# A change to a kernel

A Trainium2 kernel in Tile for eight cores. Each change is traced through the code before it is run; then its result is given, and at the end why.

## The inputs

From the reference program:

~~~python
kernel_name = 'mk_flamingo_gated_d1_seqx_r4_226f30'
~~~

The reference program's inputs, by name, type and shape, before any split over the cores:

~~~text
x: bfloat16 [4, 512, 256]
ctx_1024: bfloat16 [4, 512, 256]
fside_BxSx3_0: bfloat16 [4, 512, 3]
g_xattn: bfloat16 [1]
g_ffn: bfloat16 [1]
L0_xattn_Wq: bfloat16 [256, 256]
L0_xattn_bq: bfloat16 [256]
L0_xattn_Wk: bfloat16 [256, 256]
L0_xattn_bk: bfloat16 [256]
L0_xattn_Wv: bfloat16 [256, 256]
L0_xattn_bv: bfloat16 [256]
L0_xattn_Wo: bfloat16 [256, 256]
L0_xattn_bo: bfloat16 [256]
L0_xattn_dist_emb: bfloat16 [33, 16]
L0_ffn_gate_w: bfloat16 [16, 256]
L0_ffn_w1: bfloat16 [16, 256, 128]
L0_ffn_w3: bfloat16 [16, 256, 128]
L0_ffn_w2: bfloat16 [16, 128, 256]
~~~

## The kernel

This version passes the check below. Parts that the changes do not touch are left out, as marked.

~~~python
import concourse.bass as bass
import concourse.tile as tile
from concourse import mybir
from concourse.masks import make_identity
BF = mybir.dt.bfloat16
F32 = mybir.dt.float32
ACT = mybir.ActivationFunctionType
OP = mybir.AluOpType
AXL = mybir.AxisListType
I32 = mybir.dt.int32
U16 = mybir.dt.uint16
ET = mybir.EngineType
AX = ("core_a", "core_b")
TBASE = 2178
BINS = [(5.0 * b / 32) ** 2 for b in range(33)]
def input_shard_spec():
    return {
        "x": (AX, "hbm", None),
        "ctx_1024": (AX, None, None),
        "fside_BxSx3_0": (AX, None, None),
    }
def kernel(tc, ins, outs):
    nc = tc.nc
    x_d, ctx_d, pos_d = ins["x"][0], ins["ctx_1024"][0], ins["fside_BxSx3_0"][0]
    emb_d = ins["L0_xattn_dist_emb"]
    out_d = outs[0]
    PE, V, S, G = nc.tensor, nc.vector, nc.scalar, nc.gpsimd
    with tc.sbuf_pool(name="c", bufs=1) as cp, \
         tc.sbuf_pool(name="w", bufs=2) as wk, \
         tc.psum_pool(name="big", bufs=2) as pb, \
         tc.psum_pool(name="sml", bufs=2) as ps, \
         tc.psum_pool(name="acc", bufs=2) as pa, \
         tc.manual_schedule():
        def T(shape, dt=BF, name=None):
            return cp.tile(shape, dt, name=name)
        def PS(dt=F32, name="p"):
            return ps.tile([128, 512], dt, tag="s", name=name)
        def PA(dt=F32, name="p"):
            return pa.tile([128, 512], dt, tag="a", name=name)
        xt = T([128, 2, 256], name="xt")
        cx = T([128, 4, 256], name="cx")
        wts = {n: T([128, 2, 256], name=n) for n in ("Wq", "Wk", "Wv", "Wo")}
        bcol = {n: T([128, 2], name=n) for n in ("bk", "bq", "bv")}
        bo = T([1, 256], name="bo")
        em = T([128, 33, 16], name="em")
        posk = T([128, 4, 3], name="posk")
        gts = T([128, 2], name="gts")
        gw = T([16, 256], name="gw")
        w1 = T([128, 16, 2, 128], name="w1")
        w3 = T([128, 16, 2, 128], name="w3")
        w2 = T([128, 16, 256], name="w2")
        def ldw(eng, n):
            eng.dma_start(out=wts[n][:], in_=ins["L0_xattn_" + n].rearrange("(o p) n -> p o n", p=128))
        nc.scalar.dma_start(out=xt[:], in_=x_d.rearrange("(t p) d -> p t d", p=128))
        ldw(nc.scalar, "Wk")
        pid = nc.sync.partition_id()
        half = pid % 2
        cv = ctx_d.rearrange("(t p) d -> p t d", p=128)
        nc.sync.dma_start(out=cx[:, 0:2], in_=cv[:, bass.ds(half * 2, 2)])
        ldw(nc.sync, "Wq")
        nc.sync.dma_start(out=cx[:, 2:4], in_=cv[:, bass.ds(2 - half * 2, 2)])
        pv = pos_d.rearrange("(t p) c -> p t c", p=128)
        nc.sync.dma_start(out=posk[:, 0:2], in_=pv[:, bass.ds(half * 2, 2)])
        nc.sync.dma_start(out=posk[:, 2:4], in_=pv[:, bass.ds(2 - half * 2, 2)])
        ldw(nc.sync, "Wv")
        ldw(nc.sync, "Wo")
        nc.sync.dma_start(out=gts[:, 0:1], in_=ins["g_xattn"][:].partition_broadcast(128))
        nc.sync.dma_start(out=gts[:, 1:2], in_=ins["g_ffn"][:].partition_broadcast(128))
        nc.sync.dma_start(out=bo[:], in_=ins["L0_xattn_bo"].rearrange("(o p) -> o p", o=1))
        nc.sync.dma_start(out=gw[:], in_=ins["L0_ffn_gate_w"][:, :])
        for c in range(2):
            e = slice(c * 8, c * 8 + 8)
            nc.sync.dma_start(out=w1[:, e], in_=ins["L0_ffn_w1"][e].rearrange("e (p o) i -> p e o i", o=2))
            nc.sync.dma_start(out=w3[:, e], in_=ins["L0_ffn_w3"][e].rearrange("e (p o) i -> p e o i", o=2))
            nc.sync.dma_start(out=w2[:, e], in_=ins["L0_ffn_w2"][e].rearrange("e i h -> i e h"))
        wz = T([128, 256], name="wz")
        V.memset(wz[:], 0.0)
        ones = T([1, 128], name="ones")
        V.memset(ones[:], 1.0)
        mhalf = T([128, 2], F32, name="mhalf")
        V.memset(mhalf[:], -0.5)
        idf = T([128, 128], F32, name="idf")
        make_identity(nc, idf[:])
        idb = T([128, 128], name="idb")
        V.tensor_copy(idb[:], idf[:])
        VA = T([128, 4, 16, 17], name="VA")
        G.memset(VA[:, :, :, 16:17], 1.0)
        hmask = T([128, 4], F32, name="hmask")
        V.tensor_reduce(hmask[:], idf[:].rearrange("p (c h d) -> p h c d", c=2, d=16), AXL.XY, OP.add)
        M4 = T([128, 4, 128], name="M4")
        hm8 = T([128, 8], F32, name="hm8")
        V.tensor_reduce(hm8[:], idf[:].rearrange("p (h d) -> p h d", d=16), AXL.X, OP.add)
        emT = T([128, 16, 33], name="emT")
        for n in ("bk", "bq", "bv"):
            nc.gpsimd.dma_start(out=bcol[n][:], in_=ins["L0_xattn_" + n].rearrange("(o p) -> p o", p=128))
        nc.gpsimd.dma_start(out=em[:], in_=emb_d[:, :].partition_broadcast(128))
        G.tensor_copy(M4[:], hmask[:].unsqueeze(2).to_broadcast([128, 4, 128]))
        atw = T([1, 1], F32, name="atw")
        S.activation(atw[:], ones[0:1, 0:1], ACT.Exp)
        warm = pb.tile([128, 2, 512], F32, tag="b", name="warm")
        def heat(n, dst=None):
            for _ in range(n):
                PE.matmul(warm[:, 0, 0:256] if dst is None else dst, wz[:, 0:128], wz[:], start=True, stop=True)
        heat(16)
        st = T([128, 2, 6], F32, name="st")
        mv1 = T([128, 2, 2], F32, name="mv1")
        rs1 = T([128, 2], F32, name="rs1")
        def ln1(t):
            V.bn_stats(st[:, t, :], xt[:, t, :])
            V.bn_aggr(mv1[:, t, :], st[:, t, :])
            V.tensor_scalar(rs1[:, t:t + 1], mv1[:, t, 1:2], 1e-5, None, OP.add)
            G.tensor_tensor(rs1[:, t:t + 1], rs1[:, t:t + 1], mhalf[:, 0:1], OP.pow)
        ln1(0)
# ... lines 114 to 116 left out
        G.memset(pk9[:, :, 6:9], 1.0)
        G.memset(pq9[:, :, 3:6], 1.0)
        thr = T([128, 34], F32, name="thr")
        G.iota(thr[:], [[1, 34]], base=0, channel_multiplier=0, allow_small_or_imprecise_dtypes=True)
        G.tensor_tensor(thr[:], thr[:], thr[:], OP.mult)
        G.tensor_scalar(thr[:], thr[:], 25.0 / 1024, None, OP.mult)
        G.memset(thr[:, 33:34], 3e38)
        sx = T([128, 2, 2, 16], F32, name="sx")
        G.memset(sx[:], -60.0)
        VAg = T([128, 2, 16, 17], name="VAg")
        G.memset(VAg[:], 1.0)
        gl = T([128, 6], F32, name="gl")
        G.memset(gl[:], 0.0)
        oneb = T([128, 1], name="oneb")
        G.memset(oneb[:], 1.0)
        onec = T([128, 1], F32, name="onec")
        G.memset(onec[:], 1.0)
        psq = T([128, 4, 3], F32, name="psq")
        n2 = T([128, 4], F32, name="n2")
        def pos_rows():
            G.tensor_tensor(psq[:], posk[:, :, 0:3], posk[:, :, 0:3], OP.mult)
            G.tensor_tensor(n2[:], psq[:, :, 0], psq[:, :, 1], OP.add)
            G.tensor_tensor(n2[:], n2[:], psq[:, :, 2], OP.add)
            G.tensor_scalar(n2[:], n2[:], 1.0 - 2.0 ** -18, None, OP.mult)
            G.tensor_copy(pk9[:, :, 0:3], posk[:, :, 0:3])
            G.tensor_scalar(pq9[:, :, 0:3], posk[:, 0:2, 0:3], -2.0, None, OP.mult)
            for i in range(3):
                G.tensor_copy(pk9[:, :, 3 + i], n2[:])
                if i < 2:
                    G.tensor_tensor(n2[:], n2[:], pk9[:, :, 3 + i], OP.subtract)
            G.tensor_copy(pq9[:, :, 6:9], pk9[:, 0:2, 3:6])
        pos_rows()
        xh = T([128, 2, 256], name="xh")
        cT = T([128, 2, 512], name="cT")
        KT = T([128, 2, 512], name="KT")
        xT = T([128, 2, 256], name="xT")
        qs = T([128, 2, 256], name="qs")
        Qe = T([128, 2, 4, 256], name="Qe")
        bqf = T([128, 2], F32, name="bqf")
        tpc, kps, tpxs, qps, vps = {}, {}, {}, {}, {}
        def ctx_T_pe(hb):
            tp = tpc[hb] = PS(BF, "tpc") if hb == 0 else PA(BF, "tpc")
            for o in range(2):
                for k in range(2):
                    PE.transpose(tp[:, o * 256 + k * 128:o * 256 + (k + 1) * 128],
                                 cx[:, hb * 2 + k, o * 128:(o + 1) * 128], idb[:])
        def ctx_T_ev(hb):
            (V.tensor_copy if hb == 0 else S.copy)(cT[:, :, hb * 256:(hb + 1) * 256], tpc[hb][:].rearrange("p (o k) -> p o k", o=2))
        def k_pe(hb):
            kp = kps[hb] = PA(F32, "kp") if hb == 0 else PS(F32, "kp")
            for f in range(2):
                for o in range(2):
                    PE.matmul(kp[:, f * 256:(f + 1) * 256], wts["Wk"][:, o, f * 128:(f + 1) * 128],
                              cT[:, o, hb * 256:(hb + 1) * 256],
                              start=(f == 0 and o == 0), stop=(o == 1), skip_group_check=True)
        def k_ev(hb):
            ks = slice(hb * 256, (hb + 1) * 256)
            for f in range(2):
                src = kps[hb][:, f * 256:(f + 1) * 256]
                if hb == 0:
                    S.activation(KT[:, f, ks], src, ACT.Identity, bias=bcol["bk"][:, f:f + 1])
                else:
                    V.tensor_scalar(KT[:, f, ks], src, bkf[:, f:f + 1], None, OP.add)
        def xh_dve(t):
            V.tensor_scalar(xh[:, t, :], xt[:, t, :], mv1[:, t, 0:1], rs1[:, t:t + 1], OP.subtract, OP.mult)
        def x_T_pe(t):
            tp = tpxs[t] = PS(BF, "tpx")
            for o in range(2):
                PE.transpose(tp[:, o * 128:(o + 1) * 128], xh[:, t, o * 128:(o + 1) * 128], idb[:])
        def x_T_ev(t):
            V.tensor_copy(xT[:, :, t * 128:(t + 1) * 128], tpxs[t][:, 0:256].rearrange("p (o q) -> p o q", o=2))
        def q_pe(t):
            qp = qps[t] = PS(F32, "qp")
            for f in range(2):
                for o in range(2):
                    PE.matmul(qp[:, f * 128:(f + 1) * 128], wts["Wq"][:, o, f * 128:(f + 1) * 128],
                              xT[:, o, t * 128:(t + 1) * 128],
                              start=(f == 0 and o == 0), stop=(o == 1), skip_group_check=True)
        def q_ev(t, f):
            q = slice(t * 128, (t + 1) * 128)
            V.tensor_scalar(qs[:, f, q], qps[t][:, f * 128:(f + 1) * 128], bqf[:, f:f + 1], 0.25, OP.add, OP.mult)
            (G if t else V).tensor_tensor(Qe[:, f, :, q], qs[:, f, q].unsqueeze(1).to_broadcast([128, 4, 128]), M4[:], OP.mult)
        def v_pe(kb):
            vp = vps[kb] = PS(F32, "vp")
            for o in range(2):
                PE.matmul(vp[:, 0:256], cT[:, o, kb * 128:(kb + 1) * 128], wts["Wv"][:, o, :], start=(o == 0), stop=(o == 1))
        def v_ev(kb):
            V.tensor_copy(VA[:, kb, :, 0:16], vps[kb][:, 0:256].rearrange("p (h d) -> p h d", d=16))
        xh_dve(0)
# ... lines 206 to 208 left out
        x_T_ev(0)
        bkf = T([128, 2], F32, name="bkf")
        V.tensor_copy(bqf[:], bcol["bq"][:])
        f0 = T([128, 16], F32, name="f0")
        f0b = T([128, 16], name="f0b")
        Fd = T([128, 16, 128], name="Fd")
        k_pe(0)
        k_ev(0)
        q_pe(0)
        q_ev(0, 0)
        xh_dve(1)
        ctx_T_pe(1)
        heat(5)
        pT = T([9, 6, 128], name="pT")
        cand = [T([128, 2, 2, 128], name="cand%d" % i) for i in range(2)]
        cnt = T([128, 2, 2], F32, name="cnt")
        ncand = T([1, 2], F32, name="ncand")
        ncandi = T([1, 3], I32, name="ncandi")
        nps = {}
        def near_T():
            tp = ps.tile([128, 1024], BF, tag="s", name="tpn")
            for i in range(6):
                src = pk9[:, i, :] if i < 4 else pq9[:, i - 4, :]
                PE.transpose(tp[0:9, i * 128:(i + 1) * 128], src, idb[:])
            V.tensor_copy(pT[:].rearrange("p a q -> p (a q)"), tp[0:9, 0:768])
        def near_d2(i):
            np_ = nps[i] = PS(F32, "nd")
            for k in range(2):
                PE.matmul(np_[:, k * 256:(k + 1) * 256], pT[:, i * 2 + k, :], pT[:, 4:6, :].rearrange("p a q -> p (a q)"),
                          start=(k == 0), stop=True, skip_group_check=True)
        def near_c(i):
            for qb in range(2):
                V.tensor_scalar(cand[i][:, :, qb, :], nps[i][:].rearrange("p (k a q) -> p k a q", k=2, a=2)[:, :, qb, :],
                                25.0, None, OP.is_lt, OP.add, accum_out=cnt[:, i, qb:qb + 1])
        def near_n():
            tp = PS(F32, "nn")
            PE.matmul(tp[0:1, 0:4], onec[:], cnt[:].rearrange("p i a -> p (i a)"), start=True, stop=True)
            V.tensor_copy(ncand[:], tp[0:1, 0:2])
            V.scalar_tensor_tensor(ncand[:], ncand[:], -128.0, tp[0:1, 2:4], OP.add, OP.add)
            V.tensor_scalar(ncandi[:, 0:2], ncand[:], 0.0, None, OP.max)
            V.scalar_tensor_tensor(ncandi[:, 2:3], ncand[:, 0:1], 0.0, ncand[:, 1:2], OP.max, OP.add)
        ex2 = T([128, 2, 2, 16], F32, name="ex2")
        def near_self():
            for qb in range(2):
                G.tensor_tensor(cand[0][:, qb, qb, :], cand[0][:, qb, qb, :], idb[:], OP.subtract)
            G.tensor_copy(emT[:], em[:].rearrange("p b h -> p h b"))
        def near_fix(qb):
            q = slice(qb * 128, (qb + 1) * 128)
            W = lambda shape, dt, name: wk.tile(shape, dt, name=name, bufs=1)
            gp = PS(F32, "gp")
            cs = [cand[kb // 2][:, kb % 2, qb, :] for kb in range(4)]
            for kb in range(4):
                PE.matmul(gp[:, 256:259], cs[kb], posk[:, kb, :], start=(kb == 0), stop=(kb == 3), skip_group_check=True)
                PE.matmul(gp[:, 259:260], cs[kb], oneb[:], start=False, stop=(kb == 3), skip_group_check=True)
            kg = PS(F32, "kg")
            for kb in range(4):
                for o in range(2):
                    PE.matmul(kg[:, o * 128:(o + 1) * 128], cx[:, kb, o * 128:(o + 1) * 128], cs[kb],
                              start=(kb == 0 and o == 0), stop=(kb == 3), skip_group_check=True)
            pg = W([128, 4], F32, "pg")
            V.tensor_copy(pg[:], gp[:, 256:260])
            cg = W([128, 2, 128], BF, "cg")
            V.tensor_copy(cg[:].rearrange("p o q -> p (o q)"), kg[:, 0:256])
            far = W([128, 1], F32, "far")
            G.tensor_scalar(far[:], pg[:, 3:4], 0.5, 1e30, OP.is_lt, OP.mult)
            df = W([128, 3], F32, "df")
            G.tensor_tensor(df[:], pg[:, 0:3], posk[:, qb, 0:3], OP.subtract)
            G.tensor_tensor(df[:], df[:], df[:], OP.mult)
            G.tensor_tensor(far[:], far[:], df[:, 0:1], OP.add)
            G.tensor_tensor(far[:], far[:], df[:, 1:2], OP.add)
            G.tensor_tensor(far[:], far[:], df[:, 2:3], OP.add)
            ge = W([128, 34], F32, "ge")
            G.tensor_scalar(ge[:], thr[:], far[:], None, OP.is_le)
            oh = W([128, 33], BF, "oh")
            G.tensor_tensor(oh[:], ge[:, 0:33], ge[:, 1:34], OP.subtract)
            G.tensor_scalar(gl[:, 4 + qb:5 + qb], pg[:, 3:4], 1.5, -1000.0, OP.is_gt, OP.mult)
            hot(0, 4)
            kq = PS(F32, "kq")
            for f in range(2):
                for o in range(2):
                    PE.matmul(kq[:, f * 128:(f + 1) * 128], wts["Wk"][:, o, f * 128:(f + 1) * 128], cg[:, o, :],
                              start=(f == 0 and o == 0), stop=(o == 1), skip_group_check=True)
            for o in range(2):
                PE.matmul(kq[:, 256:512], cg[:, o, :], wts["Wv"][:, o, :], start=False, stop=(o == 1), skip_group_check=True)
            kr = W([128, 2, 128], BF, "kr")
            for f in range(2):
                V.tensor_scalar(kr[:, f, :], kq[:, f * 128:(f + 1) * 128], bkf[:, f:f + 1], None, OP.add)
            pr = W([128, 2, 128], F32, "pr")
            V.tensor_tensor(pr[:], kr[:], qs[:, :, q], OP.mult)
            hot(0, 4)
            for f in range(2):
                PE.matmul(gp[:, f * 8:f * 8 + 8], pr[:, f, :], hm8[:], start=(f == 0), stop=True, skip_group_check=True)
            V.tensor_copy(VAg[:, qb, :, 0:16], kq[:, 256:512].rearrange("p (h d) -> p h d", d=16))
            V.tensor_copy(sx[:, qb, 1, :], gp[:, 0:16])
            eo = W([128, 16, 33], BF, "eo")
            V.tensor_tensor(eo[:], emT[:], oh[:].unsqueeze(1).to_broadcast([128, 16, 33]), OP.mult)
            V.tensor_reduce(sx[:, qb, 0, :], eo[:], AXL.X, OP.add)
            V.tensor_tensor(sx[:, qb, 0, :], sx[:, qb, 0, :], em[:, 32, :], OP.subtract)
            V.tensor_tensor(sx[:, qb, 0, :], sx[:, qb, 0, :], sx[:, qb, 1, :], OP.add)
        ld = lambda i: nc.values_load(ncandi[0:1, i:i + 1], engines=[ET.PE, ET.DVE, ET.Pool], min_val=0, max_val=1 << 18)
        regs = {}
        def near_ld():
            regs[2] = ld(2)
        def near_if():
            with tc.If(regs[2] > 0):
                for qb in range(2):
                    with tc.If(ld(qb) > 0):
                        near_fix(qb)
        cor = T([128, 2, 16, 17], F32, name="cor")
        lim = T([128, 2, 16], F32, name="lim")
        def near_ex(qb):
            S.activation(ex2[:, qb].rearrange("p a h -> p (a h)"), sx[:, qb].rearrange("p a h -> p (a h)"), ACT.Exp)
        def near_cor(qb):
            df = wk.tile([128, 16], F32, name="cdf")
            V.tensor_tensor(df[:], ex2[:, qb, 0, :], ex2[:, qb, 1, :], OP.subtract)
            V.tensor_tensor(cor[:, qb], VAg[:, qb], df[:].unsqueeze(2).to_broadcast([128, 16, 17]), OP.mult)
            V.tensor_scalar(lim[:, qb], ex2[:, qb, 1, :], 0.25, 1e-25, OP.mult, OP.max)
        ctx_T_ev(1)
        V.tensor_sub(f0[:], em[:, 0, :], em[:, 32, :])
        S.activation(f0b[:], f0[:], ACT.Exp)
        G.affine_select(Fd[:], f0b[:].unsqueeze(2).to_broadcast([128, 16, 128]), [[0, 16], [1, 128]],
                        OP.is_equal, 1.0, base=0, channel_multiplier=-1)
        q_ev(0, 1)
        V.tensor_copy(bkf[:], bcol["bk"][:])
        P = {(qb, kb): T([128, 16, 128], name="P%d%d" % (qb, kb)) for qb in range(2) for kb in range(4)}
        op = {}
        started = set()
        tg = T([128, 2], F32, name="tg")
        gwT = T([128, 2, 16], BF, name="gwT")
        KB = {0: (1, 0, 2, 3), 1: (1, 0, 2, 3)}
        def dec(n):
            return n // 8, KB[n // 8][n // 2 % 4], n % 2
        def scores(n):
            qb, kb, j = dec(n)
            q = slice(qb * 128, (qb + 1) * 128)
            k = slice(kb * 128, (kb + 1) * 128)
            sp = pb.tile([128, 8, 128], F32, tag="b", name="sp")
            for c in range(2):
                rows = slice(c * 64, c * 64 + 64)
                PE.matmul(sp[:, c * 4:c * 4 + 4, :], KT[rows, j, k], Qe[rows, j, :, q], start=True, stop=True)
            return sp
        def exps(n, sp):
            qb, kb, j = dec(n)
            S.activation(P[qb, kb][:, j * 8:j * 8 + 8, :], sp[:], ACT.Exp)
        def dmul(n):
            qb, kb, j = dec(n)
            if qb == kb:
                t = P[qb, kb][:, j * 8:j * 8 + 8, :]
                (V if j else G).tensor_tensor(t, t, Fd[:, j * 8:j * 8 + 8, :], OP.mult)
        def av(n):
            qb, kb, j = dec(n)
            first = qb not in started
            started.add(qb)
            if qb not in op:
                op[qb] = PA(F32, "op%d" % qb)
            ov = op[qb][:, 0:272].rearrange("p (h d) -> p h d", d=17)
            for h in range(j * 8, j * 8 + 8):
                PE.matmul(ov[:, h, :], P[qb, kb][:, h, :], VA[:, kb, h, :],
                          start=(first and h == j * 8), stop=(n % 8 >= 6), skip_group_check=True)
        x1 = T([128, 2, 256], F32, name="x1")
        x2T = T([128, 2, 256], name="x2T")
        sT = T([16, 256], name="sT")
        mine = [T([128, 256 + 8 * t], name="mine%d" % t) for t in range(2)]
        every = [T([128, 8, 256 + 8 * t], name="every%d" % t) for t in range(2)]
        unsafe = T([128, 1], F32, name="unsafe")
        unsafei = T([1, 1], I32, name="unsafei")
        bb = T([1, 256], name="bb")
        rsum = T([128, 2], F32, name="rsum")
        ocs = {}
        def post(qb, main=True):
            q = slice(qb * 128, (qb + 1) * 128)
            ov = op[qb][:, 0:272].rearrange("p (h d) -> p h d", d=17)
            if main:
                oc = ocs[qb] = wk.tile([128, 16, 17], F32, name="oc")
                V.tensor_tensor(oc[:], ov, cor[:, qb], OP.add)
                ov = oc[:]
            rec = wk.tile([128, 16], F32, name="rec")
            V.reciprocal(rec[:], ov[:, :, 16])
            at = wk.tile([128, 16, 16], BF, name="at")
            V.tensor_tensor(at[:], ov[:, :, 0:16], rec[:].unsqueeze(2).to_broadcast([128, 16, 16]), OP.mult)
            yield "at"
            tp = PS(BF, "tpa")
            aT = wk.tile([128, 2, 128], BF, name="aT")
            for o in range(2):
                PE.transpose(tp[:, o * 128:(o + 1) * 128], at[:].rearrange("p h d -> p (h d)")[:, o * 128:(o + 1) * 128], idb[:])
            V.tensor_copy(aT[:].rearrange("p o q -> p (o q)"), tp[:, 0:256])
            yield "aT"
            pp = PS(F32, "pp")
            PE.matmul(pp[:, 0:256], ones[:], bb[:], start=True, stop=False)
            for o in range(2):
                PE.matmul(pp[:, 0:256], aT[:, o, :], wts["Wo"][:, o, :], start=False, stop=(o == 1))
            V.scalar_tensor_tensor(x1[:, qb, :], pp[:, 0:256], tg[:, 0:1], xt[:, qb, :], OP.mult, OP.add)
            st = wk.tile([128, 6], F32, name="l2st")
            mv = wk.tile([128, 2], F32, name="l2mv")
            rs = wk.tile([128, 1], F32, name="l2rs")
# ... lines 404 to 408 left out
            xf = wk.tile([128, 256], F32, name="xf")
# ... lines 410 to 416 left out
            xlT = wk.tile([128, 2, 128], BF, name="xlT")
# ... lines 418 to 423 left out
            m8 = wk.tile([128, 8], F32, name="m8")
            V.max(m8[:], lp[:, 0:16])
            lg = wk.tile([128, 16], F32, name="lg")
            V.tensor_copy(lg[:], lp[:, 0:16])
            nm = wk.tile([128, 1], F32, name="nm")
            V.tensor_scalar(nm[:], m8[:, 0:1], -0.5, None, OP.mult)
            ex = wk.tile([128, 16], F32, name="ex")
            th = wk.tile([128, 16], F32, name="th")
            S.activation(th[:], lg[:], ACT.Tanh, bias=nm[:], scale=0.5)
            V.memset(m8[:, 4:8], 3e38)
            mr = wk.tile([128, 16], F32, name="mr")
# ... lines 435 to 437 left out
            sc = wk.tile([128, 16], BF, name="sc")
            sm = wk.tile([128, 1], F32, name="sm")
            den = wk.tile([128, 16], F32, name="den")
# ... lines 441 to 451 left out
        def safe(qb):
            ok = wk.tile([128, 16], F32, name="ok")
            den = ocs[qb][:, :, 16]
            V.scalar_tensor_tensor(ok[:], den, 1.0, lim[:, qb], OP.mult, OP.is_gt, accum_out=gl[:, qb:qb + 1])
            V.tensor_scalar(ok[:], den, 1e25, None, OP.is_lt, OP.add, accum_out=gl[:, 2 + qb:3 + qb])
        def flag():
            V.memset(mine[1][:, 257:264], 0.0)
            V.tensor_reduce(unsafe[:], gl[:], AXL.X, OP.add)
            V.tensor_scalar(mine[1][:, 256:257], unsafe[:], 63.5, None, OP.is_lt)
        yp = {}
        gt, mm, aa = {}, {}, {}
        def gu(qb, blk, parts):
            q = slice(qb * 128, (qb + 1) * 128)
            if 0 in parts:
                gt[qb, blk] = pb.tile([128, 2, 512], F32, tag="b", name="gu")
            t = gt[qb, blk]
            for part in parts:
                b, w = ((0, w1), (1, w3))[part // 2]
                for j in (part % 2 * 2, part % 2 * 2 + 1):
                    for o in range(2):
                        PE.matmul(t[:, b, j * 128:(j + 1) * 128], w[:, blk * 4 + j, o, :], x2T[:, o, q],
                                  start=(j == 0 and o == 0), stop=(o == 1), skip_group_check=True)
            if 3 in parts:
                m = mm[qb, blk] = wk.tile([128, 512], BF, name="m", bufs=6)
                S.activation(m[:], t[:, 0, :], ACT.Silu)
        def mu(qb, blk):
            m2 = wk.tile([128, 512], BF, name="m2", bufs=8)
            V.tensor_tensor(m2[:], mm[qb, blk][:], gt[qb, blk][:, 1, :], OP.mult)
            mm[qb, blk] = m2
        sbp, sbq = {}, {}
        def sb(qb, blk):
            q = slice(qb * 128, (qb + 1) * 128)
            t = sbq[qb, blk] = PS(F32, "sb")
            for j in range(4):
                e = blk * 4 + j
                PE.matmul(t[:, j * 128:(j + 1) * 128], idb[0:16, e:e + 1].to_broadcast([16, 128]), sT[:, q],
                          start=(j == 0), stop=True, skip_group_check=True)
        def sbc(qb, blk):
            sb(qb, blk)
            c = sbp[qb, blk] = wk.tile([128, 512], BF, name="sbs", bufs=4)
            S.copy(c[:], sbq[qb, blk][:])
        def ms(qb, blk):
            a = aa[qb, blk] = wk.tile([128, 512], BF, name="a", bufs=8)
            V.tensor_tensor(a[:], mm[qb, blk][:], sbp[qb, blk][:], OP.mult)
        def dn(qb, blk):
            if blk == 0:
                yp[qb] = PA(F32, "yp%d" % qb)
            for j in range(4):
                e = blk * 4 + j
                PE.matmul(yp[qb][:, 0:256], aa[qb, blk][:, j * 128:(j + 1) * 128], w2[:, e, :], start=(e == 0), stop=(e == 15))
        def fin(qb):
            V.scalar_tensor_tensor(mine[qb][:, 0:256], yp[qb][:, 0:256], rsum[:, qb:qb + 1], x1[:, qb, :], OP.mult, OP.add)
        sps = {0: scores(0)}
        k_pe(1)
        gps = {}
        def gate_pe():
            tp = gps[0] = PS(BF, "tpg")
            for o in range(2):
                PE.transpose(tp[:, o * 16:(o + 1) * 16], gw[:].rearrange("e (a o) -> e o a", o=2)[:, o, :], idb[0:16, 0:16])
            V.tensor_copy(gwT[:].rearrange("p o e -> p (o e)"), tp[:, 0:32])
        def bias_pe():
            tp = PS(F32, "tpb")
            PE.matmul(tp[0:1, 0:256], ones[:, 0:1], bo[:], start=True, stop=False)
            for o in range(2):
                PE.matmul(tp[0:1, 0:256], bcol["bv"][:, o:o + 1], wts["Wo"][:, o, :], start=False, stop=(o == 1))
            V.tensor_copy(bb[:], tp[0:1, 0:256])
        def go(g, upto):
            for tag in g:
                if tag == upto:
                    return
        def hot(qb, k):
            for _ in range(k):
                PE.matmul(op[qb][:, 272:512], wz[:, 0:128], wz[:, 0:240], start=False, stop=True, skip_group_check=True)
        def hot0(k):
            new = 0 not in op
            if new:
                op[0] = PA(F32, "op0")
            for i in range(k):
                PE.matmul(op[0][:, 272:512], wz[:, 0:128], wz[:, 0:240], start=(new and i == 0), stop=True, skip_group_check=True)
        p0, p1 = post(0), post(1)
        diag = {m for m in range(16) if dec(m)[0] == dec(m)[1]}
        L = lambda f, *a: (lambda: f(*a))
        steps = {
            0: [L(k_ev, 1), L(v_pe, 1), L(v_ev, 1)],
            1: [L(v_pe, 0), L(v_ev, 0), L(x_T_pe, 1), L(x_T_ev, 1)],
            2: [L(dmul, 2), L(near_T), L(av, 0)],
            3: [L(near_d2, 0), L(av, 1), L(near_c, 0)],
            4: [L(near_d2, 1), L(near_c, 1), L(near_self), L(q_pe, 1)],
            5: [L(q_ev, 1, 0), L(near_n), L(q_ev, 1, 1), L(hot0, 2)],
            6: [L(near_ld), L(v_pe, 2), L(dmul, 3), L(v_ev, 2), L(av, 2), L(hot, 0, 1)],
            7: [L(hot, 0, 2), L(near_if), lambda: S.activation(tg[:], gts[:], ACT.Tanh)],
            8: [L(dmul, 8), L(av, 4), L(av, 5), L(v_pe, 3), L(v_ev, 3), L(hot, 0, 1)],
            9: [L(dmul, 9), L(bias_pe), L(av, 3), L(av, 6), L(av, 7), L(hot, 0, 1)],
            10: [L(near_ex, 0), L(near_ex, 1), L(near_cor, 0), L(go, p0, "at"), L(av, 10), L(hot, 1, 2)],
            11: [L(go, p0, "aT"), L(av, 9), L(hot, 1, 2), L(go, p0, "rs")],
            12: [L(av, 8), L(av, 11), L(gate_pe), L(go, p0, "xf"), L(hot, 1, 2)],
            13: [L(av, 12), L(hot, 1, 2), L(near_cor, 1)],
            14: [L(av, 13), L(go, p0, "x2T"), L(hot, 1, 2)],
            15: [L(av, 14), L(hot, 1, 1)],
        }
        for n in range(16):
            if n + 1 < 16:
                sps[n + 1] = scores(n + 1)
            exps(n, sps[n])
            for f in steps[n]:
                f()
        A = (0, 1, 2, 3)
        av(15)
        go(p1, "at")
        gu(0, 0, A)
        go(p0, "ex")
        go(p1, "aT")
        mu(0, 0)
        go(p1, "rs")
        gu(0, 1, A)
        mu(0, 1)
        gu(0, 2, A)
        go(p1, "xf")
        go(p0, "sc")
        go(p1, "x2T")
        gu(0, 3, A)
        go(p0, "sT")
        mu(0, 2)
        go(p1, "lp")
        sbc(0, 0)
        gu(1, 0, A)
        go(p1, "ex")
        mu(0, 3)
        ms(0, 0)
        sbc(0, 1)
        gu(1, 1, A)
        go(p1, "sc")
        mu(1, 0)
        go(p1, "sT")
        ms(0, 1)
        sbc(0, 2)
# ... lines 588 to 616 left out
        def dense():
            posk2 = T([16, 96], name="posk2")
            posq2 = T([32, 24], name="posq2")
            half2 = nc.sync.partition_id() % 2
            kv = pos_d.rearrange("(a b) c -> a (b c)", a=16)
            nc.sync.dma_start(out=posk2[0:8], in_=kv[bass.ds(half2 * 8, 8), :])
            nc.sync.dma_start(out=posk2[8:16], in_=kv[bass.ds(8 - half2 * 8, 8), :])
            nc.sync.dma_start(out=posq2[:], in_=pos_d.rearrange("(a b) c -> a (b c)", a=64)[bass.ds(half2 * 32, 32), :])
# ... lines 625 to 659 left out
            def bias(qg):
                acc = wk.tile([128, 8, 32], F32, name="dacc", bufs=1)
                d = wk.tile([128, 8, 32], F32, name="dd2", bufs=1)
                y = wk.tile([128, 8, 2, 16], F32, name="dy", bufs=1)
# ... lines 664 to 673 left out
                t0 = wk.tile([128, 8, 16], F32, name="dt0", bufs=1)
                V.tensor_scalar(t0[:], y[:, :, 0, :], 66.0, float(TBASE), OP.mult, OP.add)
                idx = wk.tile([128, 4, 8, 4], U16, name="didx")
                for kb in range(4):
                    V.scalar_tensor_tensor(idx[:, kb], y[:, :, 1, kb * 4:kb * 4 + 4], 2.0, t0[:, :, kb * 4:kb * 4 + 4], OP.mult, OP.add)
                for kb in range(4):
                    g = wk.tile([128, 1024], BF, name="gat%d_%d" % (qg % 2, kb), bufs=1)
# ... lines 681 to 688 left out
            for qb in range(2):
# ... lines 690 to 693 left out
                for rnd in range(2):
                    for kb in range(4):
                        Pt = P[qb, kb]
                        for w in range(2):
                            sp = pb.tile([128, 2, 512], F32, tag="b", name="spd")
# ... lines 699 to 726 left out
                    if not rnd:
                        nm = wk.tile([128, 16], F32, name="dnm", bufs=1)
# ... lines 729 to 733 left out
                        nmb = wk.tile([128, 16], BF, name="dnmb", bufs=1)
# ... lines 735 to 748 left out
        def send(every):
            with tc.collective(replica_groups=[list(range(8))], shared_outs=[e[:] for e in every], sems=2) as cc:
                for t in range(2):
                    cc.remote_dma_broadcast_einops(every[t][:], mine[t][:], remote_sem=cc.sems[t], repeat="R p f -> S p R f")
                    cc.wait_inc(cc.sems[t], 16, acquire=[every[t][:]])
            for t in range(2):
                nc.sync.dma_start(out=out_d.rearrange("b (h t p) d -> t p (b h) d", h=2, p=128)[t], in_=every[t][:, :, 0:256])
        send(every)
        V.tensor_reduce(unsafe[:], every[1][:, :, 256], AXL.X, OP.add)
        tp = PS(F32, "gd")
# ... lines 759 to 765 left out
~~~

## The check

Each version is built for the chip and then run in the instruction-level simulator with its race detector on. The run must end, and the outputs must be finite and agree with the reference within bounds. A version can fail by a data race, a semaphore race, a deadlock, NaN or inf, wrong values, a read of memory that it has not written, or a refusal by the build. The simulator fills memory that was never written with NaN and refuses most reads of bytes that still belong to an earlier tile. Tile gives a tile its slot at its first write; tiles of one tag take their slots in the order in which the code first writes them, while other ready work may be reordered; a deadlock over slots is found when the kernel is built.

## Change 1, to the kernel above

~~~diff
--- before.py
+++ after.py
@@ -42,7 +42,8 @@
         wts = {n: T([128, 2, 256], name=n) for n in ("Wq", "Wk", "Wv", "Wo")}
         bcol = {n: T([128, 2], name=n) for n in ("bk", "bq", "bv")}
         bo = T([1, 256], name="bo")
-        em = T([128, 33, 16], name="em")
+        em2 = T([128, 2, 16], name="em2")
+        embw = T([128, 16], name="embw")
         posk = T([128, 4, 3], name="posk")
         gts = T([128, 2], name="gts")
         gw = T([16, 256], name="gw")
@@ -67,6 +68,8 @@
         nc.sync.dma_start(out=gts[:, 0:1], in_=ins["g_xattn"][:].partition_broadcast(128))
         nc.sync.dma_start(out=gts[:, 1:2], in_=ins["g_ffn"][:].partition_broadcast(128))
         nc.sync.dma_start(out=bo[:], in_=ins["L0_xattn_bo"].rearrange("(o p) -> o p", o=1))
+        for r in (0, 64):
+            nc.sync.dma_start(out=embw[r:r + 33, :], in_=emb_d[:, :])
         nc.sync.dma_start(out=gw[:], in_=ins["L0_ffn_gate_w"][:, :])
         for c in range(2):
             e = slice(c * 8, c * 8 + 8)
@@ -90,10 +93,11 @@
         M4 = T([128, 4, 128], name="M4")
         hm8 = T([128, 8], F32, name="hm8")
         V.tensor_reduce(hm8[:], idf[:].rearrange("p (h d) -> p h d", d=16), AXL.X, OP.add)
-        emT = T([128, 16, 33], name="emT")
+        hm2 = T([128, 2, 8], name="hm2")
+        V.tensor_copy(hm2[:], hm8[:].unsqueeze(1).to_broadcast([128, 2, 8]))
         for n in ("bk", "bq", "bv"):
             nc.gpsimd.dma_start(out=bcol[n][:], in_=ins["L0_xattn_" + n].rearrange("(o p) -> p o", p=128))
-        nc.gpsimd.dma_start(out=em[:], in_=emb_d[:, :].partition_broadcast(128))
+        nc.gpsimd.dma_start(out=em2[:], in_=emb_d[0:33:32].partition_broadcast(128))
         G.tensor_copy(M4[:], hmask[:].unsqueeze(2).to_broadcast([128, 4, 128]))
         atw = T([1, 1], F32, name="atw")
         S.activation(atw[:], ones[0:1, 0:1], ACT.Exp)
@@ -121,11 +125,11 @@
         G.tensor_tensor(thr[:], thr[:], thr[:], OP.mult)
         G.tensor_scalar(thr[:], thr[:], 25.0 / 1024, None, OP.mult)
         G.memset(thr[:, 33:34], 3e38)
-        sx = T([128, 2, 2, 16], F32, name="sx")
-        G.memset(sx[:], -60.0)
-        VAg = T([128, 2, 16, 17], name="VAg")
+        oh = T([128, 2, 64], name="oh")
+        G.memset(oh[:], 0.0)
+        VAg = T([128, 16, 17], name="VAg")
         G.memset(VAg[:], 1.0)
-        gl = T([128, 6], F32, name="gl")
+        gl = T([128, 5], F32, name="gl")
         G.memset(gl[:], 0.0)
         oneb = T([128, 1], name="oneb")
         G.memset(oneb[:], 1.0)
@@ -220,10 +224,7 @@
         ctx_T_pe(1)
         heat(5)
         pT = T([9, 6, 128], name="pT")
-        cand = [T([128, 2, 2, 128], name="cand%d" % i) for i in range(2)]
-        cnt = T([128, 2, 2], F32, name="cnt")
-        ncand = T([1, 2], F32, name="ncand")
-        ncandi = T([1, 3], I32, name="ncandi")
+        cand = [T([128, 2, 128], name="cand%d" % i) for i in range(2)]
         nps = {}
         def near_T():
             tp = ps.tile([128, 1024], BF, tag="s", name="tpn")
@@ -237,94 +238,80 @@
                 PE.matmul(np_[:, k * 256:(k + 1) * 256], pT[:, i * 2 + k, :], pT[:, 4:6, :].rearrange("p a q -> p (a q)"),
                           start=(k == 0), stop=True, skip_group_check=True)
         def near_c(i):
-            for qb in range(2):
-                V.tensor_scalar(cand[i][:, :, qb, :], nps[i][:].rearrange("p (k a q) -> p k a q", k=2, a=2)[:, :, qb, :],
-                                25.0, None, OP.is_lt, OP.add, accum_out=cnt[:, i, qb:qb + 1])
-        def near_n():
-            tp = PS(F32, "nn")
-            PE.matmul(tp[0:1, 0:4], onec[:], cnt[:].rearrange("p i a -> p (i a)"), start=True, stop=True)
-            V.tensor_copy(ncand[:], tp[0:1, 0:2])
-            V.scalar_tensor_tensor(ncand[:], ncand[:], -128.0, tp[0:1, 2:4], OP.add, OP.add)
-            V.tensor_scalar(ncandi[:, 0:2], ncand[:], 0.0, None, OP.max)
-            V.scalar_tensor_tensor(ncandi[:, 2:3], ncand[:, 0:1], 0.0, ncand[:, 1:2], OP.max, OP.add)
-        ex2 = T([128, 2, 2, 16], F32, name="ex2")
-        def near_self():
-            for qb in range(2):
-                G.tensor_tensor(cand[0][:, qb, qb, :], cand[0][:, qb, qb, :], idb[:], OP.subtract)
-            G.tensor_copy(emT[:], em[:].rearrange("p b h -> p h b"))
-        def near_fix(qb):
-            q = slice(qb * 128, (qb + 1) * 128)
-            W = lambda shape, dt, name: wk.tile(shape, dt, name=name, bufs=1)
-            gp = PS(F32, "gp")
-            cs = [cand[kb // 2][:, kb % 2, qb, :] for kb in range(4)]
+            d2 = nps[i][:].rearrange("p (k a q) -> p k a q", k=2, a=2)
+            V.tensor_scalar(cand[i][:], d2[:, :, 0, :], 25.0, None, OP.is_lt)
+            V.scalar_tensor_tensor(cand[i][:], d2[:, :, 1, :], 25.0, cand[i][:], OP.is_lt, OP.add)
+            if i == 0:
+                V.tensor_tensor(cand[0][:], cand[0][:], idb[:].unsqueeze(1).to_broadcast([128, 2, 128]), OP.subtract)
+        cg = T([128, 2, 128], name="cg")
+        pg = T([128, 4], F32, name="pg")
+        nem = T([1, 16], name="nem")
+        def near_g():
+            t = nps["g"] = PS(F32, "kg")
+            cs = [cand[kb // 2][:, kb % 2, :] for kb in range(4)]
             for kb in range(4):
-                PE.matmul(gp[:, 256:259], cs[kb], posk[:, kb, :], start=(kb == 0), stop=(kb == 3), skip_group_check=True)
-                PE.matmul(gp[:, 259:260], cs[kb], oneb[:], start=False, stop=(kb == 3), skip_group_check=True)
-            kg = PS(F32, "kg")
+                PE.matmul(t[:, 256:259], cs[kb], posk[:, kb, :], start=(kb == 0), stop=(kb == 3), skip_group_check=True)
+                PE.matmul(t[:, 259:260], cs[kb], oneb[:], start=False, stop=(kb == 3), skip_group_check=True)
             for kb in range(4):
                 for o in range(2):
-                    PE.matmul(kg[:, o * 128:(o + 1) * 128], cx[:, kb, o * 128:(o + 1) * 128], cs[kb],
-                              start=(kb == 0 and o == 0), stop=(kb == 3), skip_group_check=True)
-            pg = W([128, 4], F32, "pg")
-            V.tensor_copy(pg[:], gp[:, 256:260])
-            cg = W([128, 2, 128], BF, "cg")
-            V.tensor_copy(cg[:].rearrange("p o q -> p (o q)"), kg[:, 0:256])
-            far = W([128, 1], F32, "far")
-            G.tensor_scalar(far[:], pg[:, 3:4], 0.5, 1e30, OP.is_lt, OP.mult)
-            df = W([128, 3], F32, "df")
-            G.tensor_tensor(df[:], pg[:, 0:3], posk[:, qb, 0:3], OP.subtract)
+                    PE.matmul(t[:, o * 128:(o + 1) * 128], cx[:, kb, o * 128:(o + 1) * 128], cs[kb],
+                              start=False, stop=(kb == 3), skip_group_check=True)
+        def near_ge():
+            V.tensor_copy(pg[:], nps["g"][:, 256:260])
+            V.tensor_copy(cg[:].rearrange("p o q -> p (o q)"), nps["g"][:, 0:256])
+        def near_bin():
+            far = T([128, 2], F32, name="far")
+            G.tensor_scalar(far[:], pg[:, 3:4].to_broadcast([128, 2]), 0.5, 1e30, OP.is_lt, OP.mult)
+            df = T([128, 2, 3], F32, name="df")
+            G.tensor_tensor(df[:], pg[:, 0:3].unsqueeze(1).to_broadcast([128, 2, 3]), posk[:, 0:2, :], OP.subtract)
             G.tensor_tensor(df[:], df[:], df[:], OP.mult)
-            G.tensor_tensor(far[:], far[:], df[:, 0:1], OP.add)
-            G.tensor_tensor(far[:], far[:], df[:, 1:2], OP.add)
-            G.tensor_tensor(far[:], far[:], df[:, 2:3], OP.add)
-            ge = W([128, 34], F32, "ge")
-            G.tensor_scalar(ge[:], thr[:], far[:], None, OP.is_le)
-            oh = W([128, 33], BF, "oh")
-            G.tensor_tensor(oh[:], ge[:, 0:33], ge[:, 1:34], OP.subtract)
-            G.tensor_scalar(gl[:, 4 + qb:5 + qb], pg[:, 3:4], 1.5, -1000.0, OP.is_gt, OP.mult)
-            hot(0, 4)
-            kq = PS(F32, "kq")
+            for c in range(3):
+                G.tensor_tensor(far[:], far[:], df[:, :, c], OP.add)
+            ge = T([128, 2, 34], F32, name="ge")
+            for a in range(2):
+                G.tensor_scalar(ge[:, a], thr[:], far[:, a:a + 1], None, OP.is_le)
+            G.tensor_tensor(oh[:, :, 0:33], ge[:, :, 0:33], ge[:, :, 1:34], OP.subtract)
+            G.tensor_scalar(gl[:, 4:5], pg[:, 3:4], 1.5, -1000.0, OP.is_gt, OP.mult)
+            G.tensor_scalar(nem[:], em2[0:1, 1, :], -1.0, None, OP.mult)
+        def near_kv():
+            t = nps["kv"] = PS(F32, "kq")
             for f in range(2):
                 for o in range(2):
-                    PE.matmul(kq[:, f * 128:(f + 1) * 128], wts["Wk"][:, o, f * 128:(f + 1) * 128], cg[:, o, :],
+                    PE.matmul(t[:, f * 128:(f + 1) * 128], wts["Wk"][:, o, f * 128:(f + 1) * 128], cg[:, o, :],
                               start=(f == 0 and o == 0), stop=(o == 1), skip_group_check=True)
             for o in range(2):
-                PE.matmul(kq[:, 256:512], cg[:, o, :], wts["Wv"][:, o, :], start=False, stop=(o == 1), skip_group_check=True)
-            kr = W([128, 2, 128], BF, "kr")
+                PE.matmul(t[:, 256:512], cg[:, o, :], wts["Wv"][:, o, :], start=False, stop=(o == 1), skip_group_check=True)
+        pr = T([128, 2, 2, 128], name="pr")
+        def near_qk():
             for f in range(2):
-                V.tensor_scalar(kr[:, f, :], kq[:, f * 128:(f + 1) * 128], bkf[:, f:f + 1], None, OP.add)
-            pr = W([128, 2, 128], F32, "pr")
-            V.tensor_tensor(pr[:], kr[:], qs[:, :, q], OP.mult)
-            hot(0, 4)
-            for f in range(2):
-                PE.matmul(gp[:, f * 8:f * 8 + 8], pr[:, f, :], hm8[:], start=(f == 0), stop=True, skip_group_check=True)
-            V.tensor_copy(VAg[:, qb, :, 0:16], kq[:, 256:512].rearrange("p (h d) -> p h d", d=16))
-            V.tensor_copy(sx[:, qb, 1, :], gp[:, 0:16])
-            eo = W([128, 16, 33], BF, "eo")
-            V.tensor_tensor(eo[:], emT[:], oh[:].unsqueeze(1).to_broadcast([128, 16, 33]), OP.mult)
-            V.tensor_reduce(sx[:, qb, 0, :], eo[:], AXL.X, OP.add)
-            V.tensor_tensor(sx[:, qb, 0, :], sx[:, qb, 0, :], em[:, 32, :], OP.subtract)
-            V.tensor_tensor(sx[:, qb, 0, :], sx[:, qb, 0, :], sx[:, qb, 1, :], OP.add)
-        ld = lambda i: nc.values_load(ncandi[0:1, i:i + 1], engines=[ET.PE, ET.DVE, ET.Pool], min_val=0, max_val=1 << 18)
-        regs = {}
-        def near_ld():
-            regs[2] = ld(2)
-        def near_if():
-            with tc.If(regs[2] > 0):
-                for qb in range(2):
-                    with tc.If(ld(qb) > 0):
-                        near_fix(qb)
+                V.scalar_tensor_tensor(pr[:, f], nps["kv"][:, f * 128:(f + 1) * 128].unsqueeze(1).to_broadcast([128, 2, 128]),
+                                       bkf[:, f:f + 1], qs[:, f, :].rearrange("p (a q) -> p a q", a=2), OP.add, OP.mult)
+            V.tensor_copy(VAg[:, :, 0:16], nps["kv"][:, 256:512].rearrange("p (h d) -> p h d", d=16))
+        ohT = T([128, 128], name="ohT")
+        def near_oh():
+            tp = PS(BF, "toh")
+            PE.transpose(tp[:, 0:128], oh[:].rearrange("p a b -> p (a b)"), idb[:])
+            V.tensor_copy(ohT[:], tp[:, 0:128])
+        def near_s():
+            t = nps["s"] = PS(F32, "sx")
+            for a in range(2):
+                o = t[:, a * 32:a * 32 + 32].rearrange("p (v h) -> p v h", v=2)
+                for f in range(2):
+                    PE.matmul(o[:, :, f * 8:f * 8 + 8], pr[:, f, a, :], hm2[:], start=(a == 0 and f == 0), stop=False, skip_group_check=True)
+                PE.matmul(o[:, 0, :], ohT[a * 64:a * 64 + 33, :], embw[a * 64:a * 64 + 33, :], start=False, stop=False, skip_group_check=True)
+                PE.matmul(o[:, 0, :], ones[:], nem[:], start=False, stop=True, skip_group_check=True)
+        ex2 = T([128, 2, 2, 16], F32, name="ex2")
         cor = T([128, 2, 16, 17], F32, name="cor")
         lim = T([128, 2, 16], F32, name="lim")
-        def near_ex(qb):
-            S.activation(ex2[:, qb].rearrange("p a h -> p (a h)"), sx[:, qb].rearrange("p a h -> p (a h)"), ACT.Exp)
+        def near_ex():
+            S.activation(ex2[:].rearrange("p q a h -> p (q a h)"), nps["s"][:, 0:64], ACT.Exp)
         def near_cor(qb):
             df = wk.tile([128, 16], F32, name="cdf")
             V.tensor_tensor(df[:], ex2[:, qb, 0, :], ex2[:, qb, 1, :], OP.subtract)
-            V.tensor_tensor(cor[:, qb], VAg[:, qb], df[:].unsqueeze(2).to_broadcast([128, 16, 17]), OP.mult)
+            V.tensor_tensor(cor[:, qb], VAg[:], df[:].unsqueeze(2).to_broadcast([128, 16, 17]), OP.mult)
             V.tensor_scalar(lim[:, qb], ex2[:, qb, 1, :], 0.25, 1e-25, OP.mult, OP.max)
         ctx_T_ev(1)
-        V.tensor_sub(f0[:], em[:, 0, :], em[:, 32, :])
+        V.tensor_sub(f0[:], em2[:, 0, :], em2[:, 1, :])
         S.activation(f0b[:], f0[:], ACT.Exp)
         G.affine_select(Fd[:], f0b[:].unsqueeze(2).to_broadcast([128, 16, 128]), [[0, 16], [1, 128]],
                         OP.is_equal, 1.0, base=0, channel_multiplier=-1)
@@ -535,18 +522,18 @@
             0: [L(k_ev, 1), L(v_pe, 1), L(v_ev, 1)],
             1: [L(v_pe, 0), L(v_ev, 0), L(x_T_pe, 1), L(x_T_ev, 1)],
             2: [L(dmul, 2), L(near_T), L(av, 0)],
-            3: [L(near_d2, 0), L(av, 1), L(near_c, 0)],
-            4: [L(near_d2, 1), L(near_c, 1), L(near_self), L(q_pe, 1)],
-            5: [L(q_ev, 1, 0), L(near_n), L(q_ev, 1, 1), L(hot0, 2)],
-            6: [L(near_ld), L(v_pe, 2), L(dmul, 3), L(v_ev, 2), L(av, 2), L(hot, 0, 1)],
-            7: [L(hot, 0, 2), L(near_if), lambda: S.activation(tg[:], gts[:], ACT.Tanh)],
-            8: [L(dmul, 8), L(av, 4), L(av, 5), L(v_pe, 3), L(v_ev, 3), L(hot, 0, 1)],
-            9: [L(dmul, 9), L(bias_pe), L(av, 3), L(av, 6), L(av, 7), L(hot, 0, 1)],
-            10: [L(near_ex, 0), L(near_ex, 1), L(near_cor, 0), L(go, p0, "at"), L(av, 10), L(hot, 1, 2)],
+            3: [L(near_d2, 0), L(near_c, 0), L(av, 1)],
+            4: [L(near_d2, 1), L(near_c, 1), L(q_pe, 1), L(q_ev, 1, 0)],
+            5: [L(q_ev, 1, 1), L(near_g), L(near_ge), L(near_bin)],
+            6: [L(v_pe, 2), L(v_ev, 2), L(dmul, 3), L(av, 2), L(near_kv)],
+            7: [L(near_qk), L(av, 4), lambda: S.activation(tg[:], gts[:], ACT.Tanh)],
+            8: [L(near_oh), L(dmul, 8), L(av, 5), L(v_pe, 3), L(v_ev, 3)],
+            9: [L(near_s), L(dmul, 9), L(bias_pe), L(av, 3), L(av, 6), L(av, 7)],
+            10: [L(near_ex), L(near_cor, 0), L(go, p0, "at"), L(av, 10), L(hot, 1, 1)],
             11: [L(go, p0, "aT"), L(av, 9), L(hot, 1, 2), L(go, p0, "rs")],
             12: [L(av, 8), L(av, 11), L(gate_pe), L(go, p0, "xf"), L(hot, 1, 2)],
-            13: [L(av, 12), L(hot, 1, 2), L(near_cor, 1)],
-            14: [L(av, 13), L(go, p0, "x2T"), L(hot, 1, 2)],
+            13: [L(av, 12), L(go, p0, "x2T"), L(hot, 1, 2), L(near_cor, 1)],
+            14: [L(av, 13), L(go, p0, "lp"), L(hot, 1, 2)],
             15: [L(av, 14), L(hot, 1, 1)],
         }
         for n in range(16):
~~~

### Trace

1. Hunks in order.
 - `em`, `emT` go. `em2` [128,2,16], `embw` [128,16] and `hm2` [128,2,8] come, with two sync DMAs into `embw` and one strided gpsimd DMA into `em2`.
 - `sx` goes and `oh` [128,2,64] comes. `VAg` loses its block axis, `gl` shrinks from 6 to 5 columns, and `cand[i]` becomes [128,2,128].
 - `cnt`, `ncand`, the register loads and both `tc.If` go.
 - `near_fix` is split into `near_g/ge/bin/kv/qk/oh/s`, with PSUM tiles of tag "s" (2 slots).
 - `near_ex` reads PSUM. `steps` is reordered, `hot0` is uncalled, and p0 advances to "x2T" in step 13 and "lp" in step 14.

2. Loads. `emb_d[0:33:32]` takes rows 0 and 32, shape [2,16], broadcast into [128,2,16]. `f0` reads rows 0 and 1 of `em2`, which match old bins 0 and 32. `embw[r:r+33]` for r = 0, 64 fills partitions 0–32 and 64–96. Does the sync queue cast? The Trainium skill says casting DMAs belong to GpSimd only. `bo` and most of the weights already go through sync into BF tiles; `emb_d` formerly went through gpsimd, and the inputs list gives `L0_xattn_dist_emb` as bfloat16. It is named like the other `L0_xattn_` parameters, and the dtype matches.

3. Candidates. i=0: the first op writes `cand[0]` = (d2 of block 0 < 25), and the second adds block 1. Each has one PSUM input, `d2`, and `cand` lies in SBUF. The self pair is k=0 with a=0 and k=1 with a=1, so subtracting `idb` from both k slices removes exactly one per lane from each slice. This holds.

4. Is one key per merged lane sound? If lane q has one key, near block 0 only, block 1 computes its own distance, falls in bin 32, and gets em32 − em32, a correction near zero. If queries q of both blocks are near each other, both diagonals count, giving 2 > 1.5 and −1000 in `gl[:, 4:5]`. The sum is then below 63.5, which selects the dense path. `safe` fills columns 0–3 with 16 each, 64 in all, so five columns suffice.

5. `near_g` bits. kb=0 on 256:259 has start=True and clears the bank. Column 259 and 0:256 then start clear and overwrite at kb=0, accumulating at kb=1..3. No second start occurs. Shapes: `cs[kb]` [128,128] with `posk` [128,3] gives [128,3]; `cx` slice with `cs` gives [128,128].

6. `near_bin` runs on Pool, with SBUF operands only: `pg`, `posk`, `thr`, `far`, `df`, `ge`, `oh`, `gl`, `em2`, `nem`. With no candidate, far = 1e30; `thr[32]` = 25 is below it and `thr[33]` = 3e38 above, so bin 32 is hot. Columns 33–63 of `oh` stay at the memset zero.

7. `near_qk`: in0 is PSUM broadcast to [128,2,128], `bkf` is the scalar and `qs[:, f]` has [128,2,128], so `pr[:, f]` matches. `qs` block 1 is written by `q_ev(1, …)` in steps 4 and 5, before step 7. `VAg` column 16 keeps its 1.0. `bkf` is filled before the loop. `pr` is now bf16, matching `hm2`; the rounding hits both exponentials alike.

8. `near_oh`: the transpose of [128,128] puts a·64+bin on partitions, so `ohT[64:97]` aligns with `embw[64:97]`. Both are written in full before use.

9. `near_s` bits. a=0,f=0 start clears the bank. Columns 0:8 and 16:24 are written, f=1 writes 8:16 and 24:32, then embw and nem add on 0:16. a=1 does the same on 32:64 without start, with clear bits, so it overwrites and then adds. All 64 columns are defined. The v=1 columns never see stop=True; the Trainium skill says `last_mm` acts as 0x0, and group checks are skipped.

10. Row tiles in `near_s`. a=0: embw on rows 0–32, then `ones`×`nem` on row 0, overlapping rows. Full K=128 `pr` matmuls follow. a=1: embw on rows 64–96, then `nem` on row 0, both into `o[:, 0, :]` of one bank. Could these run together? The Trainium skill says different row tiles must not access one bank at the same time, and software must order them. Its measured error is for row tiles of one tiling mode; here K=33 and K=1 imply different tile heights. It also says MATMULs start and complete in program order, but overlap between row groups is exactly how packing gains speed. No line separates the two. This stays open, a real hazard on paper without a certain report. By contrast `scores` puts its two row halves in separate banks.

11. Tag "s" order from step 3: nd0, nd1, qp1, kg, vp2, kq, toh, vp3, sx, tpb, tpa.
 - kg takes nd1's slot after `near_c(1)`, vp2 takes qp1's after `q_ev(1,1)`, and kq takes kg's after `near_ge`.
 - toh takes vp2's after `v_ev(2)`, vp3 takes kq's after `near_qk`, and sx takes toh's after its copy.
 - tpb takes vp3's, and before tpa (step 11) both slots are free, sx's after `near_ex` in step 10.
 Each reader is written before the reuse, so there is no cycle.

12. Attention order. av(4) in step 7 needs `VA` kb=2, written in step 6. av(6) needs kb=3, written in step 8. av(3) follows dmul(3). `op[0]` is now created by av(0) with start=True, as before. hot(1,1) in step 10 follows av(10), which creates `op[1]`. `tg` is written in step 7, before p0's "rs" in step 11.

13. p0: "x2T" in 13, "lp" in 14, "ex" after the loop. p1's calls show the same tag order. `near_cor(1)` in step 13 precedes p1's "at". The removed conditional blocks carried no data that a later printed reader needs: `ex2`, `cor`, `lim` and `VAg` are written under those names first.

14. Lanes without a candidate: `lim` = 0.25·exp(q·bk), against a denominator summing 512 exponentials; previously it came from −60 in a block whose `tc.If` was not taken. The check should still hold for ordinary inputs, and a failure would only choose the dense path. Whether left-out parts of `dense` and `post` use a removed name is not visible.

15. SBUF: two 1056-byte tiles and several `wk` tiles go, while additions are about 1 KiB for `pr` and small ones. No growth worth a sum.

16. Weighing. Slots, bits, shapes and values close. The riskiest new access is the a=1 `embw` matmul on rows 64–96 followed by `nem` on row 0 in one bank; the in-order start and completion of MATMULs and their different tile heights argue against a reported conflict, without closing it fully. The forecast is a pass, with a PSUM conflict as the main alternative and a refused load or operand behind it.

Verdict before the run: it passes the check (chance of passing: 66 in 100).

### Result

The version failed with a data race.

~~~text
concourse.bass_interp.WorkerRaceCondition: Worker process crashed during simulation: 1 (exit code 1), 2 (exit code 1), 3 (exit code 1), 4 (exit code 1), 5 (exit code 1), 6 (exit code 1), 7 (exit code 1), 8 (exit code 1)
Worker 1 raised bass_rust.PsumBankConflict: PSUM bank conflict (core 0): PE WRITE(sx_520) and the earlier PE WRITE(sx_520) both use PSUM bank 4, partitions 0-31, and nothing orders them: the earlier instruction is PE instruction #310 and engine PE is only synchronized with PE instructions through #280. PSUM collision: two Tensor Engine matmuls from different row tiles (stationary operands at SBUF partitions 0 and 64, tiling mode 64x128) write the same PSUM bank quadrant (partitions 0-127 and 0-127) without ordering. The PE array runs different row tiles of one tiling mode concurrently; on trn2 [cut]
Prior Instruction I-523 :  PE Matmult wait:S[DMAHW4_88]>=32 out=[dt.float32@sx_520_set:[[512, 128], [1, 16]]] in=[dt.bfloat16@embw_122_set:[[16, 33], [1, 16]], dt.bfloat16@ohT_297_set:[[128, 33], [1, 128]]] start_tensor_calc=False stop_tensor_calc=False tile_size=(64, 128) tile_position=(0, 0) ldweights=False  layer=timed_kernel
Current Instruction I-527 :  PE Matmult wait:S[DMAHW5_88]>=32 out=[dt.float32@sx_520_set+32:[[512, 128], [1, 16]]] in=[dt.bfloat16@embw_122_set+1024:[[16, 33], [1, 16]], dt.bfloat16@ohT_297_set+8192:[[128, 33], [1, 128]]] start_tensor_calc=False stop_tensor_calc=False tile_size=(64, 128) tile_position=(64, 0) ldweights=False  layer=timed_kernel
Prior Instruction Traceback:
File "kernel.py", line 544, in kernel
f()
File "kernel.py", line 520, in <lambda>
L = lambda f, *a: (lambda: f(*a))
File "kernel.py", line 301, in near_s
PE.matmul(o[:, 0, :], ohT[a * 64:a * 64 + 33, :], embw[a * 64:a * 64 + 33, :], start=False, stop=False, skip_group_ch
~~~

## Trying a fix

Step 10 names this hazard, but the reported pair is both `embw` matmuls: I-523 at (0, 0) and I-527 at (64, 0), one 64x128 mode, one bank 4 of `sx_520`. PE #310 is synchronized only through #280; the message is cut afterwards. Both products need one row tile: zero-padded, full-height `embw`.

~~~diff
--- before.py
+++ after.py
@@ -44,5 +44,5 @@
         bo = T([1, 256], name="bo")
         em2 = T([128, 2, 16], name="em2")
-        embw = T([128, 16], name="embw")
+        embw = T([128, 2, 16], name="embw")
         posk = T([128, 4, 3], name="posk")
         gts = T([128, 2], name="gts")
@@ -69,6 +69,7 @@
         nc.sync.dma_start(out=gts[:, 1:2], in_=ins["g_ffn"][:].partition_broadcast(128))
         nc.sync.dma_start(out=bo[:], in_=ins["L0_xattn_bo"].rearrange("(o p) -> o p", o=1))
-        for r in (0, 64):
-            nc.sync.dma_start(out=embw[r:r + 33, :], in_=emb_d[:, :])
+        V.memset(embw[:], 0.0)
+        for a in range(2):
+            nc.sync.dma_start(out=embw[a * 64:a * 64 + 33, a, :], in_=emb_d[:, :])
         nc.sync.dma_start(out=gw[:], in_=ins["L0_ffn_gate_w"][:, :])
         for c in range(2):
@@ -299,5 +300,5 @@
                 for f in range(2):
                     PE.matmul(o[:, :, f * 8:f * 8 + 8], pr[:, f, a, :], hm2[:], start=(a == 0 and f == 0), stop=False, skip_group_check=True)
-                PE.matmul(o[:, 0, :], ohT[a * 64:a * 64 + 33, :], embw[a * 64:a * 64 + 33, :], start=False, stop=False, skip_group_check=True)
+                PE.matmul(o[:, 0, :], ohT[:], embw[:, a, :], start=False, stop=False, skip_group_check=True)
                 PE.matmul(o[:, 0, :], ones[:], nem[:], start=False, stop=True, skip_group_check=True)
         ex2 = T([128, 2, 2, 16], F32, name="ex2")
~~~

Both products now contract all 128 partitions, so no stationary operand in `near_s` starts at partition 64. The other block's rows of `ohT` meet zeros, and `oh` is wholly written, so no NaN enters. The memset precedes both DMAs, and `embw` grows by 32 bytes per partition. The K=1 `nem` matmul beside K=128 ones resembles `ones` and `bb` in `post`. A later fault hidden by this stop remains the main risk. Chance of passing: 83 in 100.

The patched version passed the check.

The run confirms that full-height products with a zero-padded `embw` close the report; the patched version was not run on a chip. It cures the fault at the price of one more memset and 32 more bytes per partition. The try misreads one part of the message: #310 is the earlier of the two matmuls, and it is the engine PE that is synchronized only through #280, so nothing waits for #310. "Both products need one row tile" is too strong: a separate bank for each would also do. The `nem` matmul stayed and passed. No other printed place needs mending.

## Why change 1 failed

The Trainium skill's PSUM page decides by bank and quadrant, so disjoint columns do not help. Tile adds nothing beyond queue order between two TensorE writes to one bank of one tile. Before the change the bin lookup ran on the Vector engine, and `scores` gave each row half its own bank.

On a chip the outcome is unclear: the skill measured error 1004 at four or more columns, but for this sequence, with full-height matmuls between, no run shows it.

The trace in hindsight. Step 10 went wrong, and step 16 rested on it. Step 10 recalled the right rule and both `embw` row ranges, but then tested only `embw` against `nem`, 33 rows against 1, and left that pair open; step 16 took the different tile heights as grounds for a pass.

The pair across the two trips of `for a in range(2)` was never tested: equal K = 33, hence equal height, different start rows, one tile `t`. The printed slice `a * 64:a * 64 + 33` shows that.

"MATMULs start and complete in program order" was also weighed as protection. Ordered starts do not stop two matmuls from overlapping, as the step itself noted. Its own contrast with `scores` was the clue.

The message does not name the `embw`/`nem` pair. The patched version keeps the `nem` matmul beside full-height ones and passes.

To carry over. Where a loop slices a matmul's contraction rows at different start partitions and writes one PSUM tile, compare the trips with each other: equal tiling mode, different row tile and the same bank and quadrant need an order, a separate bank, or one row tile, such as one full-height contraction.
